# A change to a kernel

A Trainium2 kernel in raw Bass for eight cores. Each change is traced through the code before it is run; then its result is given, and at the end why.

## The inputs

From the reference program:

~~~python
kernel_name = 'mk_conv_seq_d1_conv_nchw256_fca91c'
_drawn_inputs = setup_inputs
def setup_inputs(seed: int = 0):
    np.random.seed(seed)
    _w = jnp.asarray
    def _rec_inputs():
        import jax
        import jax.numpy as jnp
        _gk = jax.random.key(seed)
        x = -0.0002091 + 1 * jax.random.normal(jax.random.fold_in(_gk, 1), (32, 256, 56, 56), jnp.float32)
        return x
    x = _rec_inputs()
    def _L0_conv_setup():
        import jax, jax.numpy as jnp
        import numpy as np
        N, C, H, W = (32, 256, 56, 56)
        COUT = 256
        E = 4
        D = 64
        EPS = 1e-05
        def _batchnorm(x, scale, bias):
            m = jnp.mean(x, axis=(0, 2, 3), keepdims=True)
            v = jnp.var(x, axis=(0, 2, 3), keepdims=True)
            xn = (x - m) * jax.lax.rsqrt(v + EPS)
            return xn * scale[None, :, None, None] + bias[None, :, None, None]
        key = jax.random.key(seed)
        ks = jax.random.split(key, 8)
        x = jax.random.normal(ks[0], (N, C, H, W), dtype=jnp.float32)
        dw_w = jax.random.normal(ks[1], (C, 1, 3, 3), dtype=jnp.float32) * 0.1
        bn1_scale = jnp.ones((C,), jnp.float32)
        bn1_bias = jnp.zeros((C,), jnp.float32)
        proj_w = jax.random.normal(ks[2], (D, C), dtype=jnp.float32) * 0.05
        proj_b = jnp.zeros((D,), jnp.float32)
        prototypes = jax.random.normal(ks[3], (E, D), dtype=jnp.float32) * 0.02
        gamma = jnp.array(1.0, jnp.float32)
        expert_w = jax.random.normal(ks[4], (E, COUT, C), dtype=jnp.float32) * 0.05
        bn2_scale = jnp.ones((COUT,), jnp.float32)
        bn2_bias = jnp.zeros((COUT,), jnp.float32)
        return {'x': x, 'dw_w': dw_w, 'bn1_scale': bn1_scale, 'bn1_bias': bn1_bias, 'proj_w': proj_w, 'proj_b': proj_b, 'prototypes': prototypes, 'gamma': gamma, 'expert_w': expert_w, 'bn2_scale': bn2_scale, 'bn2_bias': bn2_bias}
    _L0_conv_all = _L0_conv_setup()
    _L0_conv_in = {k: v for k, v in _L0_conv_all.items() if k in ('dw_w', 'bn1_scale', 'bn1_bias', 'proj_w', 'proj_b', 'prototypes', 'gamma', 'expert_w', 'bn2_scale', 'bn2_bias', )}
    del _L0_conv_all
    return {
        "x": x,
        "L0_conv_dw_w": _L0_conv_in["dw_w"],
        "L0_conv_bn1_scale": _L0_conv_in["bn1_scale"],
        "L0_conv_bn1_bias": _L0_conv_in["bn1_bias"],
        "L0_conv_proj_w": _L0_conv_in["proj_w"],
        "L0_conv_proj_b": _L0_conv_in["proj_b"],
        "L0_conv_prototypes": _L0_conv_in["prototypes"],
        "L0_conv_gamma": _L0_conv_in["gamma"],
        "L0_conv_expert_w": _L0_conv_in["expert_w"],
        "L0_conv_bn2_scale": _L0_conv_in["bn2_scale"],
        "L0_conv_bn2_bias": _L0_conv_in["bn2_bias"],
    }
def setup_inputs(seed=0):
    import zlib
    import numpy as np
    out = dict(_drawn_inputs(seed))
    spreads = {'L0_conv_bn1_scale': (1.0, 0.2),
     'L0_conv_bn1_bias': (0.0, 0.1),
     'L0_conv_proj_b': (0.0, 0.676),
     'L0_conv_bn2_scale': (1.0, 0.2),
     'L0_conv_bn2_bias': (0.0, 0.1)}
    factors = {}
    for name, (base, spread) in spreads.items():
        noise = np.random.default_rng([zlib.crc32(name.encode()), seed]).standard_normal(out[name].shape)
        drawn = base * np.exp(spread * noise) if base else spread * noise
        out[name] = jnp.asarray(drawn.astype(out[name].dtype))
    for name, factor in factors.items():
        out[name] = (out[name] * factor).astype(out[name].dtype)
    return out
~~~

## The kernel

This version passes the check below. Parts that the changes do not touch are left out, as marked.

~~~python
from contextlib import ExitStack
import numpy as np
import concourse.bass as bass
from concourse import mybir
fp32 = mybir.dt.float32
bf16 = mybir.dt.bfloat16
ALU = mybir.AluOpType
ACT = mybir.ActivationFunctionType
AX = mybir.AxisListType
N, C, H, W = 32, 256, 56, 56
E, D, COUT = 4, 64, 256
EPS = 1e-5
CORES = 8
OWN = COUT // CORES
P = 128
G = C // P
PIX = N * H * W
TAPS = 9
SIDE = 8
POS = SIDE * SIDE
HALO = 2
GRID = H // SIDE
GRID_ROW = GRID * N
COLS = GRID * GRID_ROW
DOWN = COLS - GRID_ROW
SUB = COLS // 4
PAIRS = C // 2
X_SLOTS, STAGE_SLOTS = 4, 4
BANK = 512
TOP = [(r, c) for c in reversed(range(SIDE)) for r in range(HALO)]
LEFT = [(r, c) for c in range(HALO) for r in range(HALO, SIDE)]
INNER = [(r, c) for r in range(HALO, SIDE) for c in range(HALO, SIDE)]
QUAD = P // 4
BASE = TOP + LEFT + INNER
SOURCE = BASE[:QUAD]
BELOW_AT, BASE_AT, BESIDE_AT = 0, QUAD, 3 * QUAD
CORNER_FROM, CORNER_AT, CORNER_STEP = len(TOP) - 4, QUAD // 2, 4
UNUSED = (-1, -1)
WINDOW = [(r + SIDE, c) for r, c in TOP] + [UNUSED] * (QUAD - CORNER_AT) + BASE + [(r, c + SIDE) for r, c in SOURCE]
for _i, (_r, _c) in enumerate(TOP[CORNER_FROM:]):
    WINDOW[CORNER_AT + _i * CORNER_STEP] = (_r + SIDE, _c + SIDE)
LAST_ROW = slice(BELOW_AT, BELOW_AT + len(TOP), 2)
LAST_COL = slice(SOURCE.index((0, 0)), SOURCE.index((SIDE - 1, 0)) + 1)
BESIDE_LAST_COL = slice(BESIDE_AT + LAST_COL.start, BESIDE_AT + LAST_COL.stop)
CORNER_LAST_ROW = slice(WINDOW.index((SIDE, SIDE + 1)), QUAD, 2 * CORNER_STEP)
CORNER_LAST_COL = slice(WINDOW.index((SIDE, SIDE)), QUAD, CORNER_STEP)
LAST_COL_ROWS = [r for r, c in SOURCE[LAST_COL]] + [r for r, c in WINDOW[CORNER_LAST_COL]]
_USED = [w for w in WINDOW if w != UNUSED and max(w) < SIDE + HALO]
# ... lines 49 to 52 left out
TERMS = 3
ROW_GROUPS = 4
GROUP_ROWS = TERMS * TAPS
PLACE = POS // ROW_GROUPS * P
BLOCK_PAIRS = 8
BLOCK_CH = 2 * BLOCK_PAIRS
BLOCKS = PAIRS // BLOCK_PAIRS
AT_ONCE = 16
PARTS = POS // AT_ONCE
OF_GROUP = AT_ONCE // ROW_GROUPS
PART_COLS = OF_GROUP * BLOCK_CH
AHEAD = 2
PART_PAIRS = [i for i in range(BLOCK_PAIRS) if i % 3][:PARTS]
PREPARE_AT = 4
KEPT = 192
KEPT_FIRST = 88
SENT = COLS - KEPT
ALL_TILES = PIX // P
SENT_TILES = POS * SENT // P
TILES = 8
TILES_OF = [2, 6] + [TILES] * (SENT_TILES // TILES - 1)
SENT_UNITS = len(TILES_OF)
TILES_OF += [TILES] * ((ALL_TILES - SENT_TILES) // TILES)
TILE_FROM = [sum(TILES_OF[:u]) for u in range(len(TILES_OF) + 1)]
UNITS = len(TILES_OF)
CV_SLOTS = 3
EXPERT_COLS = E * OWN
COLUMNS = EXPERT_COLS + D + E
TILE_AT = BANK // 2
FLUSHES = 16
FLUSH_PAIRS = PAIRS // FLUSHES
BLOCK_ENDS = [33, 65, 86, 95, UNITS]
MEASURED_PER_UNIT = 4
PIECES = 16
PIECE_TILES = ALL_TILES // PIECES
PIECE = PIECE_TILES * OWN
R_SLOTS, RING_SLOTS, LATE_SLOTS = 5, 4, 5
EARLY = R_SLOTS + LATE_SLOTS
OWN_AT = [2 * FLUSHES + 6 * i + 4 for i in range(EARLY)]
X_PLACES = R_SLOTS + RING_SLOTS + LATE_SLOTS
PE_PIECES = [1, 3, 5, 7, 9, 11, 14]
POOL_SCALES = PE_PIECES[5:]
OTHER_PIECES = [i for i in range(PIECES) if i not in PE_PIECES]
OUT_ORDER = [0, 1, 2, 3, 4, 5, 6, 7, 8, 10, 9, 12, 11, 13, 14, 15]
BANK_TILES = [13, 12, 12, 12]
TERM_AT = 32
TAPS_SIZE = 2 * BLOCK_CH * POS
X_SIZE = X_SLOTS * 2 * COLS
KEPT_SIZE = KEPT_FIRST * KEPT
PROD_SIZE = TILES * (EXPERT_COLS + D)
MIXED = ALL_TILES * OWN
LATE_AT = PROD_SIZE + MIXED
KEPT_AT = TAPS_SIZE + X_SIZE + PLACE // 2
ARENA = max(KEPT_AT + KEPT_SIZE, LATE_AT + LATE_SLOTS * PIECE)
RING = STAGE_SLOTS * COLS
RESID_KEPT = (PAIRS - KEPT_FIRST) * KEPT
# ... lines 109 to 111 left out
def build(nc, x, x_last_row, x_last_col, taps, term_masks, taps_place, bn1s, bn1b, proj, projT, projb, protoT, gamma,
          experts, bn2s, bn2b, x_own, out):
    conv = nc.dram_tensor("conv_scratch", (PAIRS, G * POS, SENT), fp32, kind="Internal").ap()
    conv_kept_dram = nc.dram_tensor("conv_of_last_columns", (PAIRS, G * POS, KEPT), fp32, kind="Internal").ap()
# ... lines 116 to 119 left out
    with ctx:
        def sb(name, shape, dt=fp32):
            return ctx.enter_context(nc.sbuf_tensor(name, shape, dt))
        def sem(name):
            return ctx.enter_context(nc.semaphore(name))
# ... lines 125 to 131 left out
        mixed = arena[:, PROD_SIZE:LATE_AT]
        mixture = mixed.rearrange("p (t o) -> p t o", o=OWN)
        SQ_AT = TILES * EXPERT_COLS
# ... lines 135 to 142 left out
        def kept_columns(first, count=1):
            where, at = (kept_first, first) if first < KEPT_FIRST else (kept_second, first - KEPT_FIRST)
            return where[:, at:at + count]
        def x_res(i):
            slot = i % X_PLACES
            where, at = (resid, slot) if slot < R_SLOTS else (ring, slot - EARLY)
            if R_SLOTS <= slot < EARLY:
                where, at = arena[:, LATE_AT:ARENA], slot - R_SLOTS
            return where[:, at * PIECE:(at + 1) * PIECE].rearrange("p (t o) -> p t o", o=OWN)
# ... lines 152 to 166 left out
        shift_terms = sb("shift_in_terms", [TERMS * TERM_AT, BANK_TILES[0], OWN], bf16)
        shift_high = sb("shift_high", [TERMS * TERM_AT, 2, OWN], bf16)
        shift_rest = sb("shift_rest", [TERMS * TERM_AT, 2, OWN])
        ident = sb("identity", [P, P])
# ... lines 171 to 173 left out
        mv1 = sb("mean_var_by_position", [P, PAIRS, 2])
# ... lines 175 to 178 left out
        half_col = sb("mean_of_half", [P, G])
        all_mean = sb("mean_of_all_everywhere", [P, P])
# ... lines 181 to 183 left out
        var1, root1, inv1, tmp1 = (sb(f"{n}1", [P, G]) for n in ("var_eps", "root", "inverse", "newton"))
# ... lines 185 to 193 left out
        mv2 = sb("mean_var2", [P, OWN, 2])
        off2, off2_sq, spread2 = sb("off_mean2", [P, OWN]), sb("off_mean2_sq", [P, OWN]), sb("spread2", [P, OWN])
        mean2, aff2 = sb("mean2", [P, OWN]), sb("affine2", [P, 2, OWN])
        var2, root2, inv2, tmp2 = (sb(f"{n}2", [P, OWN]) for n in ("var_eps", "root", "inverse", "newton"))
        psum = [ctx.enter_context(nc.psum_tensor(f"psum{i}", [P, 4 * BANK], fp32)) for i in range(2)]
        scaled_piece = psum[1][:, 0:PIECE].rearrange("p (t o) -> p t o", o=OWN)
        scale_again = psum[1][:, 4 * BANK - OWN:]
        def unit_psum(u):
            return psum[u % 2][:, 0:TILES_OF[u] * TILE_AT].rearrange("p (t c) -> p t c", c=TILE_AT)
        def part_with(p):
            block, i = p // BLOCK_PAIRS + 1, p % BLOCK_PAIRS
            return (block, PART_PAIRS.index(i)) if block < BLOCKS and i in PART_PAIRS else None
        def parts_by(p):
            return sum(part_with(q) is not None for q in range(p + 1))
        def part_places(block, part):
            return taps_at[:, block % 2, :, AT_ONCE * part:AT_ONCE * (part + 1)].rearrange("p c (g i) -> p c g i", g=ROW_GROUPS)
        def part_psum(half, at):
            return (psum[half].rearrange("p (g q) -> p g q", q=BANK)[:, :, at:at + PART_COLS]
                    .rearrange("p g (i c) -> p c g i", i=OF_GROUP))
# ... lines 213 to 224 left out
        aggregated, averages, centred = sem("aggregated"), sem("averages"), sem("centred")
        var_ready, root_ready, norm_ready = sem("var_ready"), sem("root_ready"), sem("norm_ready")
        step_done = sem("vector_step_done")
# ... lines 228 to 230 left out
        kept_copied, kept_out = sem("kept_copied"), sem("kept_stored")
        x_res_in = [sem(f"x_own_loaded{i}") for i in range(X_PLACES)]
        shifted, scaled, scaled_pool, summed = sem("x_shifted"), sem("mixture_scaled"), sem("mixture_scaled_by_pool"), sem("summed")
        out_ready, out_ready_pe = sem("out_ready"), sem("out_ready_of_pe_pieces")
        evacuated_half = sem("first_half_of_pe_piece_evacuated")
        ident_cleared, ident_ready, pe_summed, shift_ready = sem("identity_cleared"), sem("identity_ready"), sem("summed_by_pe"), sem("shift_terms_ready")
        out_stored = sem("out_stored")
        N_PARAMS = 10
        HALO_LOADS, CORNER_LOADS = 16 * 4, 16 * 2
        def wait_cleared(engine, p):
            if p < X_SLOTS // 2:
                engine.wait_ge(cleared, p + 1)
            elif p < X_SLOTS:
                engine.wait_ge(cleared_pool, p + 1 - X_SLOTS // 2)
        def load_corner(queue, p):
            s = p % X_SLOTS
            for h in range(2):
                queue.dma_start(x_rows[CORNER_AT:QUAD:CORNER_STEP, s, h * GRID:(h + 1) * GRID - 1, 0:GRID_ROW - N],
                             x[p, CORNER_FROM:len(TOP), h].rearrange("o (y q) -> o y q", q=GRID_ROW)[:, 1:, N:]
                             ).then_inc(corner_in[s], 16)
        def load_corner_ends(queue, p):
            s, across = p % X_SLOTS, len(TOP) // 2
            queue.dma_start(x_ring[CORNER_LAST_ROW, s, :, DOWN:COLS - N], x_last_row[p, across - 2:across, :, N:]).then_inc(halo_in[s], 16)
            queue.dma_start(x_rows[CORNER_LAST_COL, s, :, GRID_ROW - N:], x_last_col[p, SIDE:]).then_inc(halo_in[s], 16)
        def load_last(queue, p):
            s = p % X_SLOTS
            queue.dma_start(x_ring[LAST_ROW, s, :, DOWN:], x_last_row[p]).then_inc(halo_in[s], 16)
            queue.dma_start(x_rows[BESIDE_LAST_COL, s, :, GRID_ROW - N:], x_last_col[p, 0:SIDE]).then_inc(halo_in[s], 16)
        block = ctx.enter_context(nc.Block())
        @block.sync
        def _(sp):
            def load_patch(p):
                sp.dma_start(x_ring[BASE_AT:BESIDE_AT, p % X_SLOTS], x[p]).then_inc(patch_in[p % X_SLOTS], 16)
# ... lines 264 to 296 left out
            def load_conv(u):
                pixels, first = (conv_pixels, 0) if u < SENT_UNITS else (kept_pixels, SENT_TILES)
                sp.dma_start(y[:, u % CV_SLOTS, :, 0:TILES_OF[u] * P],
                             pixels[:, :, (TILE_FROM[u] - first) * P:(TILE_FROM[u + 1] - first) * P]
                             ).then_inc(cv_in[u % CV_SLOTS], 16)
            def load_own(i):
                sp.dma_start(x_res(i), x_own[:, i * PIECE:(i + 1) * PIECE].rearrange("p (t o) -> p t o", o=OWN)
                             ).then_inc(x_res_in[i % X_PLACES], 16)
            for u in range(CV_SLOTS):
                load_conv(u)
            for u in range(UNITS - CV_SLOTS):
# ... lines 308 to 315 left out
                if u in OWN_AT:
                    load_own(OWN_AT.index(u))
            sp.wait_ge(unit_done, UNITS)
            for i in range(EARLY, X_PLACES):
                load_own(i)
            for i in OUT_ORDER:
                if i in PE_PIECES:
                    sp.wait_ge(out_ready_pe, PE_PIECES.index(i) + 1)
                else:
                    sp.wait_ge(out_ready, OTHER_PIECES.index(i) + 1)
                sp.dma_start(out[:, i * PIECE:(i + 1) * PIECE], mixed[:, i * PIECE:(i + 1) * PIECE]
                             ).then_inc(out_stored, 16)
                if i + X_PLACES < PIECES:
                    load_own(i + X_PLACES)
            sp.wait_ge(out_stored, 16 * PIECES)
        @block.tensor
        def _(pe):
            pe.wait_ge(place_in, 16)
            pe.wait_ge(terms_ready, 1)
            def place_part(block, part, half, at):
                for i in range(AT_ONCE):
                    i, group = divmod(i, ROW_GROUPS)
                    rows, to = slice(32 * group, 32 * group + GROUP_ROWS), group * BANK + at + i * BLOCK_CH
                    done = nc.tensor.matmul(psum[half][:, to:to + BLOCK_CH], place[rows, OF_GROUP * part + i, :],
                                            tap_terms[rows, block * BLOCK_CH:(block + 1) * BLOCK_CH], start=True, stop=True)
                return done
            for part in range(PARTS):
                half, i = divmod(part, PARTS // 2)
                done = place_part(0, part, half, i * PART_COLS)
                if i == PARTS // 2 - 1:
                    done.then_inc(placed, 1)
            pe.wait_ge(placed_act, PARTS // 2)
            pe.wait_ge(placed_dve, PARTS // 2)
            for p in range(PAIRS):
                s, block = p % X_SLOTS, p // BLOCK_PAIRS
                if p >= 2:
                    pe.wait_ge(conv_kept, p - 1)
                    if part_with(p - 2):
                        pe.wait_ge(placed_act, PARTS // 2 + parts_by(p - 2))
                if p % BLOCK_PAIRS == 0:
                    pe.wait_ge(placed_act, PARTS // 2 + parts_by(p - 1))
                pe.wait_ge(below_copied, p + 1)
                pe.wait_ge(below_copied_pool, p + 1)
                pe.wait_ge(beside_copied, p + 1)
                pe.wait_ge(halo_in[s], HALO_LOADS * (p // X_SLOTS + 1))
                pe.wait_ge(corner_in[s], CORNER_LOADS * (p // X_SLOTS + 1))
                for j in range(COLS // SUB):
                    for h in range(2):
# ... lines 364 to 366 left out
                if part_with(p):
                    done = place_part(*part_with(p), p % 2, SUB)
                done.then_inc(conv_done, 1)
            pe.wait_ge(conv_kept, PAIRS)
            pe.wait_ge(fold_ready, 1)
            fold = psum[1][:, 3 * BANK:4 * BANK]
            for g in range(G):
                nc.tensor.matmul(fold[:, g * E:(g + 1) * E], proj_rows[:, g * P:(g + 1) * P], linear[:, :],
                                 start=True, stop=True)
            nc.tensor.matmul(fold[:, G * E:(G + 1) * E], ones[:, :], from_bias_sq[:, :],
                             start=True, stop=True).then_inc(folded, 1)
            pe.wait_ge(aggregated, PAIRS)
            nc.tensor.matmul(psum[0][:, 0:PAIRS], half_mean[:, :], mv1[:, :, 0], start=True, stop=True).then_inc(averages, 1)
            nc.tensor.matmul(psum[1][:, 0:G], mv1[:, :, 0], half_col[:, :], start=True, stop=True)
            pe.wait_ge(centred, 1)
            nc.tensor.matmul(psum[1][:, BANK:BANK + G], spread[:, :], half_col[:, :], start=True, stop=True).then_inc(averages, 1)
            pe.wait_ge(fold_copied, 1)
            for u in range(UNITS):
                pe.wait_ge(y_ready, G * (u + 1))
                if u >= 2:
                    pe.wait_ge(gated, u - 1)
                for t in range(TILES_OF[u]):
                    for g in range(G):
                        done = nc.tensor.matmul(unit_psum(u)[:, t, 0:COLUMNS], y[:, u % CV_SLOTS, g, t * P:(t + 1) * P],
                                                weights[:, g, :], start=g == 0, stop=g == G - 1)
                done.then_inc(unit_done, 1)
            pe.wait_ge(aggregated, PAIRS + 1)
            nc.tensor.matmul(psum[0][:, 0:OWN], all_mean[:, :], mv2[:, :, 0], start=True, stop=True).then_inc(averages, 1)
            pe.wait_ge(centred, 2)
            nc.tensor.matmul(psum[1][:, 0:OWN], all_mean[:, :], spread2[:, :], start=True, stop=True).then_inc(averages, 1)
            pe.wait_ge(ident_ready, 1)
            for k, i in enumerate(PE_PIECES):
                pe.wait_ge(x_res_in[i % X_PLACES], 16 * (i // X_PLACES + 1))
                if i in POOL_SCALES:
                    pe.wait_ge(scaled_pool, POOL_SCALES.index(i) + 1)
                else:
                    pe.wait_ge(scaled, k + 1)
                pe.wait_ge(shift_ready, 1)
                first = 0
                for bank, n in enumerate(BANK_TILES):
                    if k >= 1 and bank == 0:
                        pe.wait_ge(evacuated_half, k)
                    if k >= 1 and bank == 2:
                        pe.wait_ge(out_ready_pe, k)
                    there = psum[0][:, bank * BANK:bank * BANK + n * OWN]
                    at = i * PIECE_TILES + first
                    nc.tensor.matmul(there, ident[:, :], mixed[:, at * OWN:(at + n) * OWN], start=True, stop=False)
                    nc.tensor.matmul(there, ident[:, :], x_res(i)[:, first:first + n].rearrange("p t o -> p (t o)"),
                                     start=False, stop=False)
                    done = nc.tensor.matmul(there, term_ones[:, :], shift_terms[:, 0:n, :].rearrange("p t o -> p (t o)"),
                                            start=False, stop=True)
                    first += n
                    if bank % 2:
                        done.then_inc(pe_summed, 1)
        @block.gpsimd
        def _(pool):
            for i in range(X_SLOTS // 2, X_SLOTS):
                nc.gpsimd.memset(x_ring[0:QUAD, i], 0.0)
                nc.gpsimd.memset(x_rows[BESIDE_AT:P, i, :, GRID_ROW - N:], 0.0).then_inc(cleared_pool, 1)
                pool.wait_ge(cleared_pool, i + 1 - X_SLOTS // 2)
            nc.gpsimd.memset(ident[:, :], 0.0).then_inc(ident_cleared, 1)
            pool.wait_ge(ident_cleared, 1)
            nc.gpsimd.affine_select(out=ident[:, :], in_=ident[:, :], compare_op=ALU.not_equal, fill=1.0, base=0,
                                    pattern=[[-1, P]], channel_multiplier=1).then_inc(ident_ready, 1)
            def copy_below(p):
                if p >= AHEAD + 1:
                    pool.wait_ge(kept_copied, p - AHEAD)
                wait_cleared(pool, p)
                pool.wait_ge(patch_in[p % X_SLOTS], 16 * (p // X_SLOTS + 1))
                nc.gpsimd.tensor_copy(x_ring[BELOW_AT:BELOW_AT + len(TOP), p % X_SLOTS, 1, 0:DOWN],
                                      x_ring[BASE_AT:BASE_AT + len(TOP), p % X_SLOTS, 1, GRID_ROW:]).then_inc(below_copied_pool, 1)
            for p in range(X_SLOTS):
                wait_cleared(pool, p)
                load_corner(pool, p)
            pool.wait_ge(ident_ready, 1)
            for p in range(AHEAD):
                copy_below(p)
                pool.wait_ge(below_copied_pool, p + 1)
            for p in range(PAIRS):
                if p + AHEAD < PAIRS:
                    copy_below(p + AHEAD)
                    pool.wait_ge(below_copied_pool, p + AHEAD + 1)
                pool.wait_ge(conv_kept, p + 1)
                nc.gpsimd.tensor_copy(kept_columns(p)[:, 0], stage[:, p % STAGE_SLOTS, SENT:COLS]).then_inc(kept_copied, 1)
                if p + X_SLOTS < PAIRS:
                    load_corner(pool, p + X_SLOTS)
            pool.wait_ge(norm_ready, 2)
            def shift(i):
                pool.wait_ge(x_res_in[i % X_PLACES], 16 * (i // X_PLACES + 1))
                own = x_res(i)
                nc.gpsimd.tensor_tensor(own, own, aff2[:, 1, :].unsqueeze(1).broadcast_to([P, PIECE_TILES, OWN]),
                                        ALU.add).then_inc(shifted, 1)
            for k, i in enumerate(OTHER_PIECES):
                shift(i)
                if k in (5, 7):
                    piece = mixture[:, POOL_SCALES[(k - 5) // 2] * PIECE_TILES:(POOL_SCALES[(k - 5) // 2] + 1) * PIECE_TILES, :]
                    nc.gpsimd.tensor_tensor(piece, piece, aff2[:, 0, :].unsqueeze(1).broadcast_to([P, PIECE_TILES, OWN]),
                                            ALU.mult).then_inc(scaled_pool, 1)
        @block.scalar
        def _(act):
            def copy_below(p):
                wait_cleared(act, p)
                act.wait_ge(patch_in[p % X_SLOTS], 16 * (p // X_SLOTS + 1))
                nc.scalar.activation(x_ring[BELOW_AT:BELOW_AT + len(TOP), p % X_SLOTS, 0, 0:DOWN],
                                     x_ring[BASE_AT:BASE_AT + len(TOP), p % X_SLOTS, 0, GRID_ROW:], ACT.Copy
                                     ).then_inc(below_copied, 1)
            for p in range(AHEAD):
                copy_below(p)
                if p == 0:
                    act.wait_ge(placed, 1)
                    for part in range(PARTS // 2):
                        nc.scalar.activation(part_places(0, part), part_psum(0, part * PART_COLS), ACT.Copy).then_inc(placed_act, 1)
            for p in range(PAIRS):
                act.wait_ge(conv_done, p + 1)
                if part_with(p):
                    nc.scalar.activation(part_places(*part_with(p)), part_psum(p % 2, SUB), ACT.Copy).then_inc(placed_act, 1)
                if p >= STAGE_SLOTS:
                    act.wait_ge(conv_out[p % STAGE_SLOTS], 16 * (p // STAGE_SLOTS))
# ... lines 485 to 496 left out
            def make_y(u):
                s = u % CV_SLOTS
                act.wait_ge(cv_in[s], 16 * (u // CV_SLOTS + 1))
                for g in range(G):
                    here = y[:, s, g, 0:TILES_OF[u] * P]
                    nc.scalar.activation(here, here, ACT.Relu, bias=aff1[:, 1, g:g + 1],
                                         scale=aff1[:, 0, g:g + 1]).then_inc(y_ready, 1)
            act.wait_ge(norm_ready, 1)
            make_y(0)
            for u in range(UNITS):
                if u + 1 < UNITS:
                    make_y(u + 1)
                act.wait_ge(unit_done, u + 1)
                if u >= 1:
                    act.wait_ge(summed_q, u)
                nc.scalar.activation(squares[:, 0:TILES_OF[u]], unit_psum(u)[:, :, EXPERT_COLS:EXPERT_COLS + D], ACT.Square).then_inc(squared, 1)
                act.wait_ge(beyond_ready, u + 1)
                n = TILES_OF[u]
                nc.scalar.activation(exps[:, 0:n], beyond[:, 0:n], ACT.Exp, scale=gam[:, 2:3]).then_inc(exp_ready, 1)
            nc.scalar.activation(root_of_one[:, :], ones[:, 0:1], ACT.Sqrt)
            act.wait_ge(var_ready, 2)
            nc.scalar.activation(root2[:, :], var2[:, :], ACT.Sqrt).then_inc(root_ready, 1)
            def relu(i):
                act.wait_ge(summed, OTHER_PIECES.index(i) + 1)
                piece = mixed[:, i * PIECE:(i + 1) * PIECE]
                nc.scalar.activation(piece, piece, ACT.Relu).then_inc(out_ready, 1)
            def relu_of_pe(i):
                k = PE_PIECES.index(i)
                split, rest = i * PIECE + BANK_TILES[0] * OWN, BANK_TILES[1] * OWN
                act.wait_ge(pe_summed, 2 * k + 1)
                nc.scalar.activation(mixed[:, i * PIECE:split], psum[0][:, 0:BANK_TILES[0] * OWN], ACT.Relu)
                nc.scalar.activation(mixed[:, split:split + rest], psum[0][:, BANK:BANK + rest], ACT.Relu).then_inc(evacuated_half, 1)
                act.wait_ge(pe_summed, 2 * k + 2)
                nc.scalar.activation(mixed[:, split + rest:(i + 1) * PIECE].rearrange("p (j q) -> p j q", q=rest),
                                     psum[0][:, 2 * BANK:].rearrange("p (j q) -> p j q", q=BANK)[:, :, 0:rest],
                                     ACT.Relu).then_inc(out_ready_pe, 1)
            for i in OUT_ORDER:
                if i in PE_PIECES:
# ... lines 535 to 538 left out
        def _(dve):
            steps = [0]
            def step(instruction):
                instruction.then_inc(step_done, 1)
                steps[0] += 1
                dve.wait_ge(step_done, steps[0])
            for i in range(X_SLOTS // 2):
                nc.vector.memset(x_ring[0:QUAD, i], 0.0)
# ... lines 547 to 557 left out
            def copy_beside(p):
                s = p % X_SLOTS
                dve.wait_ge(patch_in[s], 16 * (p // X_SLOTS + 1))
                nc.vector.tensor_copy(x_rows[BESIDE_AT:P, s, :, 0:GRID_ROW - N],
                                      x_rows[BASE_AT:BASE_AT + QUAD, s, :, N:]).then_inc(beside_copied, 1)
# ... lines 563 to 584 left out
            for p in range(PAIRS):
                if p + AHEAD < PAIRS:
                    copy_beside(p + AHEAD)
                dve.wait_ge(conv_kept, p + 1)
                for j in range(COLS // SUB):
                    done = nc.vector.bn_stats(st1[:, p % STAGE_SLOTS, 6 * j:6 * (j + 1)],
                                              stage[:, p % STAGE_SLOTS, j * SUB:(j + 1) * SUB])
                done.then_inc(conv_measured, 1)
                dve.wait_ge(conv_measured, p + 1)
                nc.vector.bn_aggr(mv1[:, p, :], st1[:, p % STAGE_SLOTS, :]).then_inc(aggregated, 1)
                if p == PREPARE_AT:
                    prepare()
            def about_mean(n, off, off_sq, spread_of, mv, mean_everywhere):
                step(nc.vector.tensor_tensor(off, mv[:, :, 0], mean_everywhere, ALU.subtract))
                step(nc.vector.tensor_tensor(off_sq, off, off, ALU.mult))
                nc.vector.tensor_tensor(spread_of, off_sq, mv[:, :, 1], ALU.add).then_inc(centred, 1)
            def normalise(n, var, mean, var_eps, root, inverse, newton, aff, params):
                nc.vector.tensor_scalar(var_eps, var, EPS, None, ALU.add).then_inc(var_ready, 1)
                dve.wait_ge(root_ready, n)
                step(nc.vector.reciprocal(inverse, root))
                step(nc.vector.tensor_tensor(newton, inverse, inverse, ALU.mult))
                step(nc.vector.tensor_tensor(newton, newton, var_eps, ALU.mult))
                step(nc.vector.tensor_scalar(newton, newton, -0.5, 1.5, ALU.mult, ALU.add))
                step(nc.vector.tensor_tensor(inverse, inverse, newton, ALU.mult))
                step(nc.vector.tensor_tensor(aff[:, 0, :], inverse, params[:, 0, :], ALU.mult))
                step(nc.vector.tensor_tensor(newton, mean, aff[:, 0, :], ALU.mult))
                nc.vector.tensor_tensor(aff[:, 1, :], params[:, 1, :], newton, ALU.subtract).then_inc(norm_ready, 1)
            dve.wait_ge(folded, 1)
            fold = psum[1][:, 3 * BANK:4 * BANK]
            nc.vector.tensor_copy(weights[:, :, EXPERT_COLS + D:], fold[:, 0:G * E].rearrange("p (g e) -> p g e", g=G))
            nc.vector.tensor_copy(constant[:, :], fold[:, G * E:(G + 1) * E]).then_inc(fold_copied, 1)
            dve.wait_ge(aggregated, PAIRS)
            dve.wait_ge(averages, 1)
            about_mean(1, off_mean[:, :], off_mean_sq[:, :], spread[:, :], mv1, psum[0][:, 0:PAIRS])
            dve.wait_ge(averages, 2)
            step(nc.vector.tensor_copy(mean1[:, :], psum[1][:, 0:G]))
            normalise(1, psum[1][:, BANK:BANK + G], mean1[:, :], var1[:, :], root1[:, :], inv1[:, :], tmp1[:, :], aff1, bn1)
            blocks = list(zip([0] + BLOCK_ENDS[:-1], BLOCK_ENDS))
            to_measure = []
            def measure(count):
                done = None
                for b, k in to_measure[:count]:
                    first, end = blocks[b]
                    done = nc.vector.bn_stats(st2[:, k, b].rearrange("p h s -> p (h s)"),
                                              mixture[:, TILE_FROM[first]:TILE_FROM[end], 2 * k:2 * k + 2])
                del to_measure[:count]
                return done
            for u in range(UNITS):
                here, n = unit_psum(u), TILES_OF[u]
                def by_tile(a):
                    return a[:, 0:n].unsqueeze(2).broadcast_to([P, n, E])
                dve.wait_ge(squared, u + 1)
                nc.vector.tensor_tensor(dist[:, 0:n], here[:, :, EXPERT_COLS + D:COLUMNS],
                                        constant[:, :].unsqueeze(1).broadcast_to([P, n, E]), ALU.add)
                nc.vector.tensor_reduce(out=q_norm[:, 0:n], in_=squares[:, 0:n], axis=AX.X, op=ALU.add).then_inc(summed_q, 1)
                dve.wait_ge(summed_q, u + 1)
                step(nc.vector.tensor_tensor(dist[:, 0:n], dist[:, 0:n], by_tile(q_norm), ALU.add))
                step(nc.vector.tensor_reduce(out=nearest[:, 0:n], in_=dist[:, 0:n], axis=AX.X, op=ALU.min))
                nc.vector.tensor_tensor(beyond[:, 0:n], dist[:, 0:n], by_tile(nearest), ALU.subtract).then_inc(beyond_ready, 1)
                dve.wait_ge(exp_ready, u + 1)
                step(nc.vector.tensor_reduce(out=total[:, 0:n], in_=exps[:, 0:n], axis=AX.X, op=ALU.add))
                step(nc.vector.reciprocal(inv_total[:, 0:n], total[:, 0:n]))
                step(nc.vector.tensor_tensor(gates[:, 0:n], exps[:, 0:n], by_tile(inv_total), ALU.mult))
                nc.vector.tensor_tensor(prod[:, 0:n], here[:, :, 0:EXPERT_COLS].rearrange("p t (e o) -> p t e o", e=E),
                                        gates[:, 0:n].unsqueeze(3).broadcast_to([P, n, E, OWN]), ALU.mult).then_inc(gated, 1)
                if u in BLOCK_ENDS:
                    to_measure += [(BLOCK_ENDS.index(u), k) for k in range(OWN // 2)]
                measure(MEASURED_PER_UNIT)
                dve.wait_ge(gated, u + 1)
                step(nc.vector.tensor_tensor(prod[:, 0:n, 0:E // 2], prod[:, 0:n, 0:E // 2], prod[:, 0:n, E // 2:], ALU.add))
                step(nc.vector.tensor_tensor(mixture[:, TILE_FROM[u]:TILE_FROM[u + 1], :], prod[:, 0:n, 0], prod[:, 0:n, 1], ALU.add))
            to_measure += [(len(blocks) - 1, k) for k in range(OWN // 2)]
            step(measure(len(to_measure)))
            for o in range(OWN):
                done = nc.vector.bn_aggr(mv2[:, o, :], st2[:, o // 2, :, o % 2, :])
            done.then_inc(aggregated, 1)
            dve.wait_ge(aggregated, PAIRS + 1)
            dve.wait_ge(averages, 3)
            step(nc.vector.tensor_copy(mean2[:, :], psum[0][:, 0:OWN]))
            about_mean(2, off2[:, :], off2_sq[:, :], spread2[:, :], mv2, mean2[:, :])
            dve.wait_ge(averages, 4)
            normalise(2, psum[1][:, 0:OWN], mean2[:, :], var2[:, :], root2[:, :], inv2[:, :], tmp2[:, :], aff2, bn2)
            dve.wait_ge(norm_ready, 2)
            step(nc.vector.tensor_copy(scale_again, aff2[:, 0, :]))
            every_tile = scale_again.unsqueeze(1).broadcast_to([P, PIECE_TILES, OWN])
            def tiles_of(i):
                return mixture[:, i * PIECE_TILES:(i + 1) * PIECE_TILES, :]
            def scale(i):
                nc.vector.tensor_tensor(tiles_of(i), tiles_of(i), every_tile, ALU.mult).then_inc(scaled, 1)
            rows = slice(0, TERMS * TERM_AT)
            step(nc.vector.tensor_copy(shift_high[:, 0], aff2[rows, 1, :]))
            step(nc.vector.tensor_tensor(shift_rest[:, 0], aff2[rows, 1, :], shift_high[:, 0], ALU.subtract))
            step(nc.vector.tensor_copy(shift_high[:, 1], shift_rest[:, 0]))
            step(nc.vector.tensor_tensor(shift_rest[:, 1], shift_rest[:, 0], shift_high[:, 1], ALU.subtract))
            for term, part in enumerate((shift_high[:, 0], shift_high[:, 1], shift_rest[:, 1])):
                own = slice(term * TERM_AT, (term + 1) * TERM_AT)
                done = nc.vector.tensor_copy(shift_terms[own], part[own].unsqueeze(1).broadcast_to([TERM_AT, BANK_TILES[0], OWN]))
            done.then_inc(shift_ready, 1)
            for k, i in enumerate(OTHER_PIECES):
                if k < len(PE_PIECES) - len(POOL_SCALES):
                    scale(PE_PIECES[k])
                step(nc.vector.tensor_tensor(scaled_piece, tiles_of(i), every_tile, ALU.mult))
                dve.wait_ge(shifted, k + 1)
                nc.vector.tensor_tensor(tiles_of(i), scaled_piece, x_res(i), ALU.add).then_inc(summed, 1)
                dve.wait_ge(summed, k + 1)
def places():
    at = np.zeros((P, POS // ROW_GROUPS, P), np.float32)
    for o in range(POS):
        part, group, i = o // AT_ONCE, o % AT_ONCE // OF_GROUP, o % OF_GROUP
        for t in range(TAPS):
            k = WINDOW.index((o // SIDE + t // 3, o % SIDE + t % 3))
            for term in range(TERMS):
                at[32 * group + term * TAPS + t, OF_GROUP * part + i, k] = 1.0
    return at.astype(mybir.dt.np(bf16))
def term_masks():
    at = np.zeros((ROW_GROUPS, 32, TERMS), np.float32)
    for term in range(TERMS):
        at[:, term * TAPS:(term + 1) * TAPS, term] = 1.0
    return at.reshape(P, TERMS)
def kernel(**inputs):
# ... lines 705 to 718 left out
    for term in range(TERMS):
# ... lines 720 to 729 left out
    def own(core):
        mine = slice(core * OWN, (core + 1) * OWN)
        laid = {
            "experts": arr["expert_w"][:, mine].transpose(2, 0, 1).reshape(C, EXPERT_COLS),
            "bn2s": arr["bn2_scale"][mine], "bn2b": arr["bn2_bias"][mine],
            "x_own": by_patch[mine].transpose(2, 1, 0).reshape(P, MIXED),
        }
        return {k: np.ascontiguousarray(v) for k, v in laid.items()}
    laid = [{**shared, **own(core)} for core in range(CORES)]
    nc = bacc.Bacc("TRN2", target_bir_lowering=False, num_devices=CORES)
    args = {k: nc.dram_tensor(f"in_{k}", v.shape, mybir.dt.from_np(v.dtype), kind="ExternalInput").ap()
            for k, v in laid[0].items()}
    out = nc.dram_tensor("out", (P, MIXED), fp32, kind="ExternalOutput").ap()
# ... lines 743 to 753 left out
~~~

## The check

Each version is built for the chip and then run in the instruction-level simulator with its race detector on. The run must end, and the outputs must be finite and agree with the reference within bounds. A version can fail by a data race, a semaphore race, a deadlock, NaN or inf, wrong values, a read of memory that it has not written, or a refusal by the build. The simulator fills memory that was never written with NaN and refuses most reads of bytes that still belong to an earlier tile. The race detector takes semaphore waits and drains, with what follows from them, as order. Queue order serves between TensorE's matmuls and transposes, except in the row-tile case below; on another engine it does not order a compute instruction's write after an earlier compute instruction's read, whatever the distance. It also counts as data races, when nothing orders them, two engines on one PSUM bank and 32-partition quadrant, reads included; two matmuls from different row tiles of one tiling mode into one bank and quadrant; and two Pool instructions in which different Q7 cores both read or both write the same 16 partitions, the cores being counted from each operand's start partition. A wait on an engine's compute instruction covers its earlier compute instructions. Most reads of SBUF or PSUM bytes last written under another tensor's name are refused, padding included.

## Change 1, to the kernel above

~~~diff
--- before.py
+++ after.py
@@ -81,8 +81,7 @@
 TILE_AT = BANK // 2
 FLUSHES = 16
 FLUSH_PAIRS = PAIRS // FLUSHES
-BLOCK_ENDS = [33, 65, 86, 95, UNITS]
-MEASURED_PER_UNIT = 4
+BLOCK_ENDS = [33, 65, 84, 93, UNITS]
 PIECES = 16
 PIECE_TILES = ALL_TILES // PIECES
 PIECE = PIECE_TILES * OWN
@@ -93,6 +92,8 @@
 PE_PIECES = [1, 3, 5, 7, 9, 11, 14]
 POOL_SCALES = PE_PIECES[5:]
 OTHER_PIECES = [i for i in range(PIECES) if i not in PE_PIECES]
+FIRST_HALF = PIECE_TILES // 2
+OTHER_PARTS = [(0, 0, FIRST_HALF), (0, FIRST_HALF, PIECE_TILES)] + [(i, 0, PIECE_TILES) for i in OTHER_PIECES[1:]]
 OUT_ORDER = [0, 1, 2, 3, 4, 5, 6, 7, 8, 10, 9, 12, 11, 13, 14, 15]
 BANK_TILES = [13, 12, 12, 12]
 TERM_AT = 32
@@ -231,6 +232,7 @@
         kept_copied, kept_out = sem("kept_copied"), sem("kept_stored")
         x_res_in = [sem(f"x_own_loaded{i}") for i in range(X_PLACES)]
         shifted, scaled, scaled_pool, summed = sem("x_shifted"), sem("mixture_scaled"), sem("mixture_scaled_by_pool"), sem("summed")
+        split_done = sem("shift_split")
         out_ready, out_ready_pe = sem("out_ready"), sem("out_ready_of_pe_pieces")
         evacuated_half = sem("first_half_of_pe_piece_evacuated")
         ident_cleared, ident_ready, pe_summed, shift_ready = sem("identity_cleared"), sem("identity_ready"), sem("summed_by_pe"), sem("shift_terms_ready")
@@ -321,13 +323,16 @@
             for i in OUT_ORDER:
                 if i in PE_PIECES:
                     sp.wait_ge(out_ready_pe, PE_PIECES.index(i) + 1)
-                else:
-                    sp.wait_ge(out_ready, OTHER_PIECES.index(i) + 1)
-                sp.dma_start(out[:, i * PIECE:(i + 1) * PIECE], mixed[:, i * PIECE:(i + 1) * PIECE]
-                             ).then_inc(out_stored, 16)
+                    sp.dma_start(out[:, i * PIECE:(i + 1) * PIECE], mixed[:, i * PIECE:(i + 1) * PIECE]
+                                 ).then_inc(out_stored, 16)
+                for n, (j, first, end) in enumerate(OTHER_PARTS):
+                    if i == j:
+                        part = slice(i * PIECE + first * OWN, i * PIECE + end * OWN)
+                        sp.wait_ge(out_ready, n + 1)
+                        sp.dma_start(out[:, part], mixed[:, part]).then_inc(out_stored, 16)
                 if i + X_PLACES < PIECES:
                     load_own(i + X_PLACES)
-            sp.wait_ge(out_stored, 16 * PIECES)
+            sp.wait_ge(out_stored, 16 * (len(PE_PIECES) + len(OTHER_PARTS)))
         @block.tensor
         def _(pe):
             pe.wait_ge(place_in, 16)
@@ -377,7 +382,7 @@
                              start=True, stop=True).then_inc(folded, 1)
             pe.wait_ge(aggregated, PAIRS)
             nc.tensor.matmul(psum[0][:, 0:PAIRS], half_mean[:, :], mv1[:, :, 0], start=True, stop=True).then_inc(averages, 1)
-            nc.tensor.matmul(psum[1][:, 0:G], mv1[:, :, 0], half_col[:, :], start=True, stop=True)
+            nc.tensor.matmul(psum[1][:, 0:G], mv1[:, :, 0], half_col[:, :], start=True, stop=True).then_inc(averages, 1)
             pe.wait_ge(centred, 1)
             nc.tensor.matmul(psum[1][:, BANK:BANK + G], spread[:, :], half_col[:, :], start=True, stop=True).then_inc(averages, 1)
             pe.wait_ge(fold_copied, 1)
@@ -397,6 +402,15 @@
             pe.wait_ge(ident_ready, 1)
             for k, i in enumerate(PE_PIECES):
                 pe.wait_ge(x_res_in[i % X_PLACES], 16 * (i // X_PLACES + 1))
+                first = 0
+                for bank, n in enumerate(BANK_TILES):
+                    if k >= 1 and bank == 0:
+                        pe.wait_ge(evacuated_half, k)
+                    if k >= 1 and bank == 2:
+                        pe.wait_ge(out_ready_pe, k)
+                    nc.tensor.matmul(psum[0][:, bank * BANK:bank * BANK + n * OWN], ident[:, :],
+                                     x_res(i)[:, first:first + n].rearrange("p t o -> p (t o)"), start=True, stop=False)
+                    first += n
                 if i in POOL_SCALES:
                     pe.wait_ge(scaled_pool, POOL_SCALES.index(i) + 1)
                 else:
@@ -404,15 +418,9 @@
                 pe.wait_ge(shift_ready, 1)
                 first = 0
                 for bank, n in enumerate(BANK_TILES):
-                    if k >= 1 and bank == 0:
-                        pe.wait_ge(evacuated_half, k)
-                    if k >= 1 and bank == 2:
-                        pe.wait_ge(out_ready_pe, k)
                     there = psum[0][:, bank * BANK:bank * BANK + n * OWN]
                     at = i * PIECE_TILES + first
-                    nc.tensor.matmul(there, ident[:, :], mixed[:, at * OWN:(at + n) * OWN], start=True, stop=False)
-                    nc.tensor.matmul(there, ident[:, :], x_res(i)[:, first:first + n].rearrange("p t o -> p (t o)"),
-                                     start=False, stop=False)
+                    nc.tensor.matmul(there, ident[:, :], mixed[:, at * OWN:(at + n) * OWN], start=False, stop=False)
                     done = nc.tensor.matmul(there, term_ones[:, :], shift_terms[:, 0:n, :].rearrange("p t o -> p (t o)"),
                                             start=False, stop=True)
                     first += n
@@ -450,14 +458,15 @@
                 nc.gpsimd.tensor_copy(kept_columns(p)[:, 0], stage[:, p % STAGE_SLOTS, SENT:COLS]).then_inc(kept_copied, 1)
                 if p + X_SLOTS < PAIRS:
                     load_corner(pool, p + X_SLOTS)
-            pool.wait_ge(norm_ready, 2)
-            def shift(i):
+            pool.wait_ge(split_done, 1)
+            def shift(i, first, end):
                 pool.wait_ge(x_res_in[i % X_PLACES], 16 * (i // X_PLACES + 1))
-                own = x_res(i)
-                nc.gpsimd.tensor_tensor(own, own, aff2[:, 1, :].unsqueeze(1).broadcast_to([P, PIECE_TILES, OWN]),
+                own = x_res(i)[:, first:end]
+                nc.gpsimd.tensor_tensor(own, own, aff2[:, 1, :].unsqueeze(1).broadcast_to([P, end - first, OWN]),
                                         ALU.add).then_inc(shifted, 1)
-            for k, i in enumerate(OTHER_PIECES):
-                shift(i)
+            for part in OTHER_PARTS:
+                shift(*part)
+                k = OTHER_PIECES.index(part[0])
                 if k in (5, 7):
                     piece = mixture[:, POOL_SCALES[(k - 5) // 2] * PIECE_TILES:(POOL_SCALES[(k - 5) // 2] + 1) * PIECE_TILES, :]
                     nc.gpsimd.tensor_tensor(piece, piece, aff2[:, 0, :].unsqueeze(1).broadcast_to([P, PIECE_TILES, OWN]),
@@ -516,10 +525,18 @@
             nc.scalar.activation(root_of_one[:, :], ones[:, 0:1], ACT.Sqrt)
             act.wait_ge(var_ready, 2)
             nc.scalar.activation(root2[:, :], var2[:, :], ACT.Sqrt).then_inc(root_ready, 1)
+            act.wait_ge(split_done, 1)
+            for term, part in enumerate((shift_high[:, 0], shift_high[:, 1], shift_rest[:, 1])):
+                own = slice(term * TERM_AT, (term + 1) * TERM_AT)
+                done = nc.scalar.activation(shift_terms[own], part[own].unsqueeze(1).broadcast_to([TERM_AT, BANK_TILES[0], OWN]),
+                                            ACT.Copy)
+            done.then_inc(shift_ready, 1)
             def relu(i):
-                act.wait_ge(summed, OTHER_PIECES.index(i) + 1)
-                piece = mixed[:, i * PIECE:(i + 1) * PIECE]
-                nc.scalar.activation(piece, piece, ACT.Relu).then_inc(out_ready, 1)
+                for n, (j, first, end) in enumerate(OTHER_PARTS):
+                    if i == j:
+                        act.wait_ge(summed, n + 1)
+                        part = mixed[:, i * PIECE + first * OWN:i * PIECE + end * OWN]
+                        nc.scalar.activation(part, part, ACT.Relu).then_inc(out_ready, 1)
             def relu_of_pe(i):
                 k = PE_PIECES.index(i)
                 split, rest = i * PIECE + BANK_TILES[0] * OWN, BANK_TILES[1] * OWN
@@ -603,9 +620,8 @@
                 dve.wait_ge(root_ready, n)
                 step(nc.vector.reciprocal(inverse, root))
                 step(nc.vector.tensor_tensor(newton, inverse, inverse, ALU.mult))
-                step(nc.vector.tensor_tensor(newton, newton, var_eps, ALU.mult))
-                step(nc.vector.tensor_scalar(newton, newton, -0.5, 1.5, ALU.mult, ALU.add))
-                step(nc.vector.tensor_tensor(inverse, inverse, newton, ALU.mult))
+                step(nc.vector.scalar_tensor_tensor(newton, newton, -0.5, var_eps, ALU.mult, ALU.mult))
+                step(nc.vector.scalar_tensor_tensor(inverse, newton, 1.5, inverse, ALU.add, ALU.mult))
                 step(nc.vector.tensor_tensor(aff[:, 0, :], inverse, params[:, 0, :], ALU.mult))
                 step(nc.vector.tensor_tensor(newton, mean, aff[:, 0, :], ALU.mult))
                 nc.vector.tensor_tensor(aff[:, 1, :], params[:, 1, :], newton, ALU.subtract).then_inc(norm_ready, 1)
@@ -618,6 +634,7 @@
             about_mean(1, off_mean[:, :], off_mean_sq[:, :], spread[:, :], mv1, psum[0][:, 0:PAIRS])
             dve.wait_ge(averages, 2)
             step(nc.vector.tensor_copy(mean1[:, :], psum[1][:, 0:G]))
+            dve.wait_ge(averages, 3)
             normalise(1, psum[1][:, BANK:BANK + G], mean1[:, :], var1[:, :], root1[:, :], inv1[:, :], tmp1[:, :], aff1, bn1)
             blocks = list(zip([0] + BLOCK_ENDS[:-1], BLOCK_ENDS))
             to_measure = []
@@ -641,51 +658,48 @@
                 step(nc.vector.tensor_tensor(dist[:, 0:n], dist[:, 0:n], by_tile(q_norm), ALU.add))
                 step(nc.vector.tensor_reduce(out=nearest[:, 0:n], in_=dist[:, 0:n], axis=AX.X, op=ALU.min))
                 nc.vector.tensor_tensor(beyond[:, 0:n], dist[:, 0:n], by_tile(nearest), ALU.subtract).then_inc(beyond_ready, 1)
+                if u in BLOCK_ENDS:
+                    to_measure += [(BLOCK_ENDS.index(u), k) for k in range(OWN // 2)]
+                measure(1)
                 dve.wait_ge(exp_ready, u + 1)
                 step(nc.vector.tensor_reduce(out=total[:, 0:n], in_=exps[:, 0:n], axis=AX.X, op=ALU.add))
                 step(nc.vector.reciprocal(inv_total[:, 0:n], total[:, 0:n]))
                 step(nc.vector.tensor_tensor(gates[:, 0:n], exps[:, 0:n], by_tile(inv_total), ALU.mult))
                 nc.vector.tensor_tensor(prod[:, 0:n], here[:, :, 0:EXPERT_COLS].rearrange("p t (e o) -> p t e o", e=E),
                                         gates[:, 0:n].unsqueeze(3).broadcast_to([P, n, E, OWN]), ALU.mult).then_inc(gated, 1)
-                if u in BLOCK_ENDS:
-                    to_measure += [(BLOCK_ENDS.index(u), k) for k in range(OWN // 2)]
-                measure(MEASURED_PER_UNIT)
+                measure((u >= BLOCK_ENDS[2]) + (u >= BLOCK_ENDS[3]))
                 dve.wait_ge(gated, u + 1)
                 step(nc.vector.tensor_tensor(prod[:, 0:n, 0:E // 2], prod[:, 0:n, 0:E // 2], prod[:, 0:n, E // 2:], ALU.add))
                 step(nc.vector.tensor_tensor(mixture[:, TILE_FROM[u]:TILE_FROM[u + 1], :], prod[:, 0:n, 0], prod[:, 0:n, 1], ALU.add))
+            assert not to_measure
             to_measure += [(len(blocks) - 1, k) for k in range(OWN // 2)]
             step(measure(len(to_measure)))
             for o in range(OWN):
                 done = nc.vector.bn_aggr(mv2[:, o, :], st2[:, o // 2, :, o % 2, :])
             done.then_inc(aggregated, 1)
             dve.wait_ge(aggregated, PAIRS + 1)
-            dve.wait_ge(averages, 3)
+            dve.wait_ge(averages, 4)
+            about_mean(2, off2[:, :], off2_sq[:, :], spread2[:, :], mv2, psum[0][:, 0:OWN])
             step(nc.vector.tensor_copy(mean2[:, :], psum[0][:, 0:OWN]))
-            about_mean(2, off2[:, :], off2_sq[:, :], spread2[:, :], mv2, mean2[:, :])
-            dve.wait_ge(averages, 4)
+            dve.wait_ge(averages, 5)
             normalise(2, psum[1][:, 0:OWN], mean2[:, :], var2[:, :], root2[:, :], inv2[:, :], tmp2[:, :], aff2, bn2)
             dve.wait_ge(norm_ready, 2)
             step(nc.vector.tensor_copy(scale_again, aff2[:, 0, :]))
-            every_tile = scale_again.unsqueeze(1).broadcast_to([P, PIECE_TILES, OWN])
-            def tiles_of(i):
-                return mixture[:, i * PIECE_TILES:(i + 1) * PIECE_TILES, :]
-            def scale(i):
-                nc.vector.tensor_tensor(tiles_of(i), tiles_of(i), every_tile, ALU.mult).then_inc(scaled, 1)
             rows = slice(0, TERMS * TERM_AT)
             step(nc.vector.tensor_copy(shift_high[:, 0], aff2[rows, 1, :]))
             step(nc.vector.tensor_tensor(shift_rest[:, 0], aff2[rows, 1, :], shift_high[:, 0], ALU.subtract))
             step(nc.vector.tensor_copy(shift_high[:, 1], shift_rest[:, 0]))
-            step(nc.vector.tensor_tensor(shift_rest[:, 1], shift_rest[:, 0], shift_high[:, 1], ALU.subtract))
-            for term, part in enumerate((shift_high[:, 0], shift_high[:, 1], shift_rest[:, 1])):
-                own = slice(term * TERM_AT, (term + 1) * TERM_AT)
-                done = nc.vector.tensor_copy(shift_terms[own], part[own].unsqueeze(1).broadcast_to([TERM_AT, BANK_TILES[0], OWN]))
-            done.then_inc(shift_ready, 1)
-            for k, i in enumerate(OTHER_PIECES):
-                if k < len(PE_PIECES) - len(POOL_SCALES):
-                    scale(PE_PIECES[k])
-                step(nc.vector.tensor_tensor(scaled_piece, tiles_of(i), every_tile, ALU.mult))
+            nc.vector.tensor_tensor(shift_rest[:, 1], shift_rest[:, 0], shift_high[:, 1], ALU.subtract).then_inc(split_done, 1)
+            def every_tile(count):
+                return scale_again.unsqueeze(1).broadcast_to([P, count, OWN])
+            for k, (i, first, end) in enumerate(OTHER_PARTS):
+                if k < len(PE_PIECES) - len(POOL_SCALES) + 1 and k != 1:
+                    own = mixture[:, PE_PIECES[max(k - 1, 0)] * PIECE_TILES:(PE_PIECES[max(k - 1, 0)] + 1) * PIECE_TILES, :]
+                    nc.vector.tensor_tensor(own, own, every_tile(PIECE_TILES), ALU.mult).then_inc(scaled, 1)
+                own = mixture[:, i * PIECE_TILES + first:i * PIECE_TILES + end, :]
+                step(nc.vector.tensor_tensor(scaled_piece[:, first:end], own, every_tile(end - first), ALU.mult))
                 dve.wait_ge(shifted, k + 1)
-                nc.vector.tensor_tensor(tiles_of(i), scaled_piece, x_res(i), ALU.add).then_inc(summed, 1)
+                nc.vector.tensor_tensor(own, scaled_piece[:, first:end], x_res(i)[:, first:end], ALU.add).then_inc(summed, 1)
                 dve.wait_ge(summed, k + 1)
 def places():
     at = np.zeros((P, POS // ROW_GROUPS, P), np.float32)
~~~

### Trace

1. The diff, hunk by hunk.
- `BLOCK_ENDS` becomes [33, 65, 84, 93, UNITS], and `MEASURED_PER_UNIT` goes.
- `FIRST_HALF` and `OTHER_PARTS` split piece 0 in two.
- New semaphore `split_done`.
- SP stores and waits on `out_ready` by part, with a new `out_stored` total.
- PE: a new increment of `averages` after the matmul into `psum[1][:, 0:G]`. The x matmuls of each PE piece now come first with `start=True`, ahead of the `scaled` and `shift_ready` waits, and the bank waits move with them.
- Pool: `split_done` replaces `norm_ready`, and shifts go by part.
- ACT: writes `shift_terms`, increments `shift_ready`, and does relu by part.
- DVE: two `scalar_tensor_tensor` in `normalise`, a wait on averages 3, `measure` moved, `about_mean(2)` reading `psum[0][:, 0:OWN]` with the `mean2` copy after it, averages renumbered to 4 and 5, and a rewritten final loop.

2. Block ends. ALL_TILES is 100352 / 128 = 784. SENT is 1568 - 192 = 1376, so SENT_TILES is 688. `TILES_OF` has 2 + 85 + 12 = 99 units. Blocks hold 256, 256, 152, 72 and 48 tiles. The largest `bn_stats` input is 256 * 2 = 512 elements, the size it had before. The five blocks still total 784.

3. Does `assert not to_measure` hold? Sixteen entries join at u = 33 and leave one per unit by u = 48. Those of u = 65 are gone by u = 80. Those of u = 84 leave at two per unit by u = 91. Those of u = 93 leave at three per unit over 93 to 98, which allows 18. It holds. `measure(0)` slices nothing. At u = 33 the mixture of unit 32 was written under `step`, so the reads are ordered.

4. `averages`. The PE increments now give 1 (half mean), 2 (`psum[1][:, 0:G]`), 3 (spread), 4 (all_mean of mv2), 5 (spread2). DVE waits 1, 2, 3, 4, 5 at the matching reads. All increments come from PE, whose matmuls complete in program order by the Trainium skill's TensorE page, so no wait is met by another's increment. DVE may read bank 0 of `psum[1]` while the spread matmul writes its bank 1: different banks, and `averages` 2 covers the former. Unit matmuls follow `y_ready`, behind `norm_ready`, so the first-layer statistics are read before overwriting.

5. `normalise`. With newton = inv² the first op gives -0.5 * inv² * var_eps, and the second gives (that + 1.5) * inverse, equal to the three old ops. Operands are SBUF tensors that start at partition 0, and each is under `step`. The immediate scalars are ordinary.

6. Output parts. `OTHER_PARTS` has 10 entries. `summed`, `shifted` and `out_ready` each count in that order; OUT_ORDER visits the other pieces as 0, 2, 4, 6, 8, 10, 12, 13, 15, the same order. `out_stored` total is 16 * 17, with 7 + 10 stores. The reload of slot 0 (piece 14) follows `out_ready` 2, which follows both adds of piece 0.

7. Final DVE loop. `scaled` is incremented at k = 0 (piece 1) and k = 2 to 5 (pieces 3, 5, 7, 9): five, matching the PE's waits `scaled, k + 1` for k = 0 to 4. Pool scales 11 and 14 at index 5 and 7. `scaled_piece` writes lie in `psum[1]`, after DVE's own reads.

8. `shift_terms`. ACT waits `split_done`, set by the last of the four split instructions, and the earlier ones are covered. Partition ranges 0, 32 and 64 of 32 rows are written. PE reads after `shift_ready`. Pool's `aff2` read also follows `split_done`. Closed.

9. PSUM accumulation. For each piece the x matmul opens each of banks 0 to 3 with `start=True`; the mixed and shift matmuls follow with `start=False`. One group per bank is open, so by the PSUM page no `first_mm` clears another's bits. At k = 1 bank 0 waits `evacuated_half` 1 and bank 2 waits `out_ready_pe` 1, both from ACT's work on piece 1, which needs only `pe_summed` 1 and 2. No cycle.

10. What did the old `scaled` wait also order at k = 0? The `k >= 1` guards do not apply there. The PE now runs: the matmul into `psum[0][:, 0:OWN]` (averages 4), `pe.wait_ge(centred, 2)`, the spread2 matmul into `psum[1]`, `ident_ready`, `x_res_in[1]`, then the x matmul of piece 1 into `psum[0][:, 0:13 * 32]`, bank 0, all 128 partitions. `ident_ready` was raised at the start. `x_res_in[1]` belongs to an early load: `OWN_AT[1]` is 42, so it was loaded around unit 42. The only gate late in time is `centred` 2.

11. Who reads bank 0 of `psum[0]` then? DVE runs `about_mean(2, ..., mv2, psum[0][:, 0:OWN])`. Its subtract is under `step`, and its last instruction increments `centred`. That read is therefore before the PE's write. Next on DVE is `step(nc.vector.tensor_copy(mean2[:, :], psum[0][:, 0:OWN]))`, issued after the `centred` increment. Its completion raises `step_done`, on which PE does not wait.

12. Is there another path from the copy to that matmul? `averages` 5 goes from PE to DVE, the wrong direction. `scaled` and `shift_ready` come after the copy, but PE meets them only after the four x matmuls. In the old text the copy stood before `about_mean`, so `centred` covered it, and the matmul stood behind `scaled` besides; both protections are gone. Nothing orders the DVE read of bank 0 against the PE write of bank 0.

13. Consequence. The PSUM page says a TensorE write and a VectorE read on one bank and quadrant at once collide, and it is also a write over bytes still to be read: `mean2` could take x values instead of means. On the schedule, the copy is issued right after `centred`, while PE has another matmul to do, so values may survive; the order is still missing.

14. Left-out lines (kernel, prepare, ACT 485 to 496) do not touch this stretch as far as the printed text shows; a wait by PE cannot sit there, since the PE tail is printed in full.

15. Weighing. Counts, measures, accumulation flags, parts and arithmetic close. The unordered pair in steps 10 to 12 exists on every schedule as seen by a detector that follows waits, and it is met before any value comparison. A data race on bank 0 of `psum[0]` is the forecast, with wrong values a distant second.

Verdict before the run: it fails with a data race (chance of passing: 4 in 100).

### Result

The version failed with a data race.

~~~text
PsumBankConflict: PSUM bank conflict (core 0): PE WRITE(psum0) and the earlier DVE READ(psum0) both use PSUM bank 0, partitions 0-31, and nothing orders them: the earlier instruction is DVE instruction #2017 and engine PE is only synchronized with DVE instructions through #2016.
Prior Instruction I-12552 : DVE TensorCopy out=[dt.float32@mean2_set:[[32, 128], [1, 32]]] in=[dt.float32@psum0_set:[[2048, 128], [1, 32]]]  update:S[vector_step_done]++1
Current Instruction I-5788 :  PE Matmult wait:S[x_own_loaded1]>=16 out=[dt.float32@psum0_set:[[2048, 128], [1, 416]]] in=[dt.float32@kept_and_stats1_then_x_own_set+1568:[[7840, 128], [1, 416]], dt.float32@identity_set:[[128, 128], [1, 128]]] start_tensor_calc=True stop_tensor_calc=False tile_size=(128, 128) tile_position=(0, 0) 
~~~

## Trying a fix

Steps 10 to 12 found it: DVE #2017 (I-12552) is the `mean2` copy, #2016 the instruction that raises `centred` to 2, and I-5788 the first x matmul, held only by `x_own_loaded1`. The copy needs a count of its own on which PE waits.

~~~diff
--- before.py
+++ after.py
@@ -401,4 +401,5 @@
             nc.tensor.matmul(psum[1][:, 0:OWN], all_mean[:, :], spread2[:, :], start=True, stop=True).then_inc(averages, 1)
             pe.wait_ge(ident_ready, 1)
+            pe.wait_ge(centred, 3)
             for k, i in enumerate(PE_PIECES):
                 pe.wait_ge(x_res_in[i % X_PLACES], 16 * (i // X_PLACES + 1))
@@ -681,5 +682,6 @@
             dve.wait_ge(averages, 4)
             about_mean(2, off2[:, :], off2_sq[:, :], spread2[:, :], mv2, psum[0][:, 0:OWN])
-            step(nc.vector.tensor_copy(mean2[:, :], psum[0][:, 0:OWN]))
+            nc.vector.tensor_copy(mean2[:, :], psum[0][:, 0:OWN]).then_inc(centred, 1)
+            dve.wait_ge(centred, 3)
             dve.wait_ge(averages, 5)
             normalise(2, psum[1][:, 0:OWN], mean2[:, :], var2[:, :], root2[:, :], inv2[:, :], tmp2[:, :], aff2, bn2)
~~~

PE meets `centred` 3 after the spread2 matmul and before any x matmul, so the copy is ordered before the write. The copy needs only `averages` 4, so no cycle arises. The third increment follows the second on DVE, and so cannot stand in for it at the wait for 2. The copy still follows `about_mean`. A fault hidden behind the first one is the remaining risk, a small one. Chance of passing: 90 in 100.

The patched version passed the check.

The run confirms that the wait for `centred` 3 removes the reported pair and that no other fault fails the check; the patched version was not run on a chip. It cures the fault and gives up only the overlap of the copy with the x matmuls. "held only by `x_own_loaded1`" is false: `centred` 2 and `ident_ready` also precede that matmul. Putting the copy before `about_mean` is another place.

## Why change 1 failed

By the PSUM page, a TensorE write and a VectorE read on one bank and quadrant at once raise `PSUM_COLLISION`, and colliding reads return wrong data. Before the change either the copy's place ahead of `about_mean` or the matmul's place behind `scaled` was enough. On a chip the code leaves this open, since nothing holds PE back until the copy has run; whether the two meet in time was not tested.

The trace in hindsight. The forecast was right, and by the true cause. Steps 10 to 12 decided it, and they hold: the `k >= 1` guards skip piece 1, `centred` 2 precedes the copy, and `step_done` is never awaited by PE. The doubt in step 13 about timing does not affect the check.

The counts recompute: 784 tiles, 99 units, blocks of 256, 256, 152, 72 and 48 tiles, 17 stores, `OWN_AT[1]` 42, five `scaled` increments, and five `averages`. The patched version passed with all of them as the change left them. Step 9 tested only ACT's evacuation for later pieces, and step 10 completed it for the first. Its "needs only `pe_summed` 1 and 2" is false: `OUT_ORDER` puts piece 0 first on ACT, so the waits for `summed` 1 and 2 come before piece 1. DVE reaches those without PE's final loop, so its "No cycle" stands.

Step 14 could set the left-out lines aside, because the PE tail is printed in full.

To carry over. When a matmul is hoisted above a wait, or a PSUM read is moved behind a semaphore increment, list every access of another engine to that bank and quadrant that the old wait or increment covered, and check that each is still ordered against the matmul.
